# A change to a kernel

A Trainium2 kernel in raw Bass. Each change is traced through the code before it is run; then its result is given, and at the end why.

## The inputs

From the reference program:

~~~python
kernel_name = 'mk_macaron_d1_jaxref_r8_813a41'
~~~

The reference program's inputs, by name, type and shape:

~~~text
L0_attn_x: float32 [16, 512, 128]
L0_attn_Wq: float32 [128, 128]
L0_attn_bq: float32 [128]
L0_attn_Wk: float32 [128, 128]
L0_attn_bk: float32 [128]
L0_attn_Wv: float32 [128, 128]
L0_attn_bv: float32 [128]
L0_attn_Wo: float32 [128, 128]
L0_attn_bo: float32 [128]
L0_attn_head_mask: float32 [16]
L0_ffn_gate_w: float32 [8, 128]
L0_ffn_w_gate: float32 [8, 128, 176]
L0_ffn_w_up: float32 [8, 128, 176]
L0_ffn_w_down: float32 [8, 176, 128]
L0_ffn_sw_gate: float32 [128, 352]
L0_ffn_sw_up: float32 [128, 352]
L0_ffn_sw_down: float32 [352, 128]
~~~

## The kernel

This version passes the check below. Parts that the changes do not touch are left out, as marked.

~~~python
import concourse.bass as bass
from concourse import mybir
from contextlib import ExitStack
F32 = mybir.dt.float32
F32R = mybir.dt.float32r
BF16 = mybir.dt.bfloat16
U32 = mybir.dt.uint32
I32 = mybir.dt.int32
ALU = mybir.AluOpType
ACT = mybir.ActivationFunctionType
AX = mybir.AxisListType
P = 128
D = 128
E, F, FS = 8, 176, 352
STILES = -(-FS // P)
REST = F - P
S = 512
NT = S // P
NB = 16
NT2 = 2 * NT
NPAIR = NB // 2
TOKENS = NB * NT
XRING = 3
NSENT = 3
LATE = 2
SPACED = 4
SCATTERS = 2 * NT2
BLK = NT * P
SPARE = E - 1
NBLK = 2 * NB * S // BLK + SPARE
CAP = NB * S + BLK
# ... lines 32 to 43 left out
FIRST_USES = ("x", "q", "k", "v", "m0")
X_USES = ("first", "m1", "o3", "norm", "out", "m2", "o0", "v", "x", "m3", "o1", "q", "k", "m0", "o2", "last")
# ... lines 46 to 62 left out
    def step(self, n):
        return Turn(self.j, self.k + n)
    def of(self, dram):
        return dram[self.k] if isinstance(self.j, int) else dram[self.j * 2 + self.k]
def need(eng, sem, value):
    if isinstance(value, int) and value <= 0:
        return
    eng.wait_ge(sem, value)
def every_batch(eng, batch):
    for k in range(NB):
        batch(Turn(0, k), k == 0, k == NB - 1)
class Setup:
    OWN = 4
    LATE = 11
    def __init__(self, nc, ctx, w, dram, weights, mid):
        self.nc, self.w, self.dram, self.weights = nc, w, dram, weights
        sb = lambda name, shape, dt=F32: ctx.enter_context(nc.sbuf_tensor(name, shape, dt))
        sem = lambda name: nc.alloc_semaphore(name=name)
# ... lines 81 to 93 left out
        self.x_in = [(mid[:, k * NT:(k + 1) * NT, :], dram["x"].rearrange("b (p t) d -> b p t d", p=P)[k]) for k in range(NB)]
# ... lines 95 to 114 left out
    def load(self, sp):
        dram = self.dram
        for k in range(NB):
# ... lines 118 to 124 left out
    def load_later(self, sp):
# ... lines 126 to 135 left out
        for dst, name in ((w.bv, "bv"), (w.bo, "bo")):
            sp.dma_start(dst[:], dram[name].rearrange("(a n) -> a n", a=1)
                          .to_broadcast([P, dram[name].shape[0]])).then_inc(self.attn_loaded, 16)
# ... lines 139 to 154 left out
    def load_weights(self, act):
# ... lines 156 to 166 left out
        for dst, name in ((w.token, "token"), (w.region, "region")):
# ... lines 168 to 196 left out
    def masks(self, dve):
        dve.wait_ge(self.consts_loaded, 16 * 4)
        self.nc.vector.tensor_copy(self.w.earlier[:], self.mask_pair[:, 0, :])
        self.nc.vector.tensor_copy(self.w.ones[:], self.mask_pair[:, 1, :])
# ... lines 201 to 207 left out
    V = nc.vector
# ... lines 209 to 228 left out
class AttentionFront:
    NORM_STEPS = 3
    PACK_DMA = (2 * len(PRODUCTS) + MAX_PARTS) * 16
    def __init__(self, nc, ctx, w, stream, results, slots):
        self.nc, self.w = nc, w
        sb = lambda n, shape, dt=F32: ctx.enter_context(nc.sbuf_tensor(f"attn_{n}", shape, dt))
        sem = lambda n: ctx.enter_context(nc.semaphore(f"attn_{n}"))
        pair = lambda make, n, *a: [make(f"{n}{i}", *a) for i in range(2)]
        self.stream, self.both = stream, pair(sb, "both", [P, NT, 2, D])
        self.centred, self.xn = sb("centred", [P, NT, D]), sb("xn", [P, NT, D])
        self.xt, self.xt_high, self.xt_low = sb("xt", [P, S]), sb("xt_high", [P, S], F32R), sb("xt_low", [P, S], F32R)
        self.norm = NormBuffers(sb)
# ... lines 241 to 252 left out
    def fetch(self, pool, b, first, last):
        need(pool, self.collected, b.count(1, -1))
        for n in range(first, last):
            t, choice = divmod(n, 2)
            row = self.slots[:, b.k // 2, choice, b.par * NT + t:b.par * NT + t + 1]
            self.nc.gpsimd.indirect_dma_start(self.both[b.par][:, t, choice, :], None, self.results,
                                              bass.IndirectOffsetOnAxis(ap=row, axis=0))\
                .then_inc(self.both_loaded[b.par], 16)
# ... lines 261 to 270 left out
    def clear_max_rows(self, sp, b):
        for m in range(MAX_PARTS):
            sp.dma_start(self.w.pack["q"][b.par][max_row(m):P:ROWS, :, :].bitcast(F32),
                         self.w.zero_rows[:].unsqueeze(1).to_broadcast([QUAD, NQ, S])).then_inc(self.packed[b.par], 16)
# ... lines 275 to 310 left out
    def centre(self, pool, b):
        per_row = self.norm.mean[:].unsqueeze(2).to_broadcast([P, NT, D])
# ... lines 313 to 315 left out
    def root(self, pool, b):
        pool.wait_ge(self.var_ready, b.count(1, 1))
        self.nc.gpsimd.tensor_tensor(self.norm.rstd[:], self.norm.var_eps[:], self.w.minus_half[:, 0:NT], ALU.pow)\
            .then_inc(self.norm_step, 1)
    def scale(self, pool, b, turned):
        per_row = self.norm.rstd[:].unsqueeze(2).to_broadcast([P, NT, D])
# ... lines 322 to 332 left out
    def values(self, dve, bank, b, n):
        w = self.w
        dve.wait_ge(self.x_bank_filled, n + 1)
        self.nc.vector.tensor_tensor(w.values[b.par][:, :, :, 0:HD],
                                     bank[:].rearrange("p (t h d) -> p t h d", t=NT, d=HD),
                                     w.bv[:].rearrange("p (h d) -> p h d", d=HD).unsqueeze(1)
                                     .to_broadcast([P, NT, HEADS, HD]), ALU.add).then_inc(self.x_bank_drained, 1)
# ... lines 340 to 343 left out
class Gate:
    def __init__(self, nc, ctx, name):
        self.nc = nc
        sb = lambda n, shape, dt=F32: ctx.enter_context(nc.sbuf_tensor(f"{name}_{n}", shape, dt))
        wide = lambda n: sb(n, [P, NT2, E])
        narrow = lambda n: sb(n, [P, NT2])
        self.z, self.tanh, self.first, self.second = wide("z"), wide("tanh"), wide("first"), wide("second")
        self.exps, self.scores, self.place = wide("exps"), wide("scores"), wide("place")
        self.first_ranks, self.second_ranks = wide("first_ranks"), wide("second_ranks")
        self.by_first, self.by_second = wide("by_first"), wide("by_second")
        self.denominator, self.inverse = wide("denominator"), wide("inverse")
# ... lines 355 to 357 left out
        self.chosen = sb("chosen", [P, NT2, E], BF16)
        self.sent = sb("sent", [P, E])
        self.so_far = sb("so_far", [P, E], BF16)
def dispatch(nc, name, w, mid, queue, start=None, sent=None, kept=None):
    LAG, AHEAD = 2, 3
    with ExitStack() as ctx:
        sb = lambda n, shape, dt=F32: ctx.enter_context(nc.sbuf_tensor(f"{name}_{n}", shape, dt))
        pb = lambda n, shape=(P, S): ctx.enter_context(nc.psum_tensor(f"{name}_{n}", list(shape), F32))
        sem = lambda n: nc.alloc_semaphore(name=f"{name}_{n}")
        ring = lambda make, n, count, *a: [make(f"{n}{i}", *a) for i in range(count)]
        order = tuple(range(NPAIR)) if sent is None else (0,) + tuple(range(NSENT, NPAIR)) + tuple(range(1, NSENT))
        ROUTED = NPAIR if sent is None else NPAIR - NSENT
        BEGUN = FIRST = 0 if sent is None else 1
# ... lines 371 to 375 left out
        shifts_until = lambda j: j + 1 if sent is None else j + 1 if routed_pair(j) else 1
        uses_of = lambda i, until: len([j for j in range(FIRST, min(until, FIRST + ROUTED)) if j % XRING == i])
        rows = ring(sb, "rows", XRING, [P, NT2, RW])
# ... lines 379 to 387 left out
        over = sb("over", [P, E, NB])
        below = sb("below", [P, E, E])
        after, passed = sb("after", [P, NBLK, E]), sb("passed", [P, NBLK, E])
# ... lines 391 to 396 left out
        p_turn, p_route = pb("p_turn"), pb("p_route")
        moved, measured = sem("moved"), sem("measured")
        var_ready, rstd_ready, shift_ready = sem("var_ready"), sem("rstd_ready"), sem("shift_ready")
        normed, x_turned, xt_copied, xt_high_ready, xt_low_ready = (sem(n) for n in (
            "normed", "x_turned", "xt_copied", "xt_high_ready", "xt_low_ready"))
        logits_ready, z_ready, tanh_ready, routed = (sem(n) for n in ("logits_ready", "z_ready", "tanh_ready", "routed"))
        chosen_ready, ranked, rows_ready = sem("chosen_ready"), sem("ranked"), sem("rows_ready")
        so_far_ready = sem("so_far_ready")
        scattered = ring(sem, "scattered", XRING)
        gate_ready, up_ready, silu_ready, gated_ready = (sem(n) for n in (
            "gate_ready", "up_ready", "silu_ready", "gated_ready"))
        high_ready, low_ready, down_done = sem("high_ready"), sem("low_ready"), sem("down_done")
# ... lines 409 to 414 stand in the diff
        routed_pair = lambda j: FIRST <= j < FIRST + ROUTED
        block = ctx.enter_context(nc.Block())
        @block.sync
        def _(sp):
            if start:
                start.load(sp)
                start.load_later(sp)
            sp.dma_start(queue.rows[E * CAP:E * CAP + SPARE * BLK, :], queue.pad[E * BLK:(E + SPARE) * BLK, :]).then_inc(padded, 16)
            if start:
                start.store_pack(sp)
            sp.wait_ge(table_ready, 1)
            for e in range(E):
# ... lines 427 to 434 left out
        def _(pe):
# ... lines 436 to 449 left out
                k, f = divmod(n, STILES)
                m = swidth(f)
                pe.wait_ge(low_ready, n + 1)
                if f == 0:
                    need(pe, mid_ready, k - 1)
                three(p_y[k % 2][:], [a[0:m, f, :] for a in w.down], hid_high[n % 3][0:m, :], hid_low[n % 3][0:m, :],
                      f == 0, f == STILES - 1).then_inc(down_done, 1)
            def turn_y(k):
                pe.wait_ge(y_copied, k + 1)
                for t in range(NT):
                    last = nc.tensor.transpose(p_y[k % 2][:, t * P:(t + 1) * P], yt[:, t * P:(t + 1) * P], w.ident[:])
                last.then_inc(y_turned, 1)
            def turn_x(k):
                pe.wait_ge(normed, k + 1)
                need(pe, xt_copied, k)
                for t in range(NT):
                    at = k % 2 * NT + t
                    last = nc.tensor.transpose(p_turn[:, t * P:(t + 1) * P], rows[k // 2 % XRING][:, at, 0:D], w.ident[:])
# ... lines 468 to 474 stand in the diff
                                            start=True, stop=True)
                last.then_inc(logits_ready, 1)
            def rank(j):
# ... lines 478 to 487 stand in the diff
                pe.wait_ge(so_far_ready, ROUTED + 1 - BEGUN)
                nc.tensor.matmul(p_route[:, 0:E], w.ones[:], g.so_far[:], start=True, stop=True).then_inc(counted, 1)
            if start:
                start.constants_loaded(pe)
            for j in range(-2, SHARED + 1):
                for s in range(2 * STILES):
                    n = 2 * STILES * j + s
                    if start and n == 0:
                        start.shared_ready(pe)
                    if shared_pair(j):
                        gate_up(j, n)
                    if 0 <= n - LAG < TILES_ALL:
                        down(n - LAG)
                    if s == 0 and routed_pair(j + 1):
                        logits(j + 1)
                    if s == 2 and shared_pair(j - 1):
                        turn_y(2 * j - 1)
                    if s == 3 and turned_pair(j + 2):
                        turn_x(2 * j + 4)
                    if s == 4 and turned_pair(j + 2):
                        turn_x(2 * j + 5)
                    if s == 5 and shared_pair(j):
# ... lines 510 to 516 stand in the diff
            def silu_tile(n):
                m = swidth(n % STILES)
                act.wait_ge(gate_ready, n + 1)
                need(act, gated_ready, n - 1)
                nc.scalar.activation(silu[n % 2][0:m, :], p_gate[n % 2][0:m, :], ACT.Silu).then_inc(silu_ready, 1)
            def high_tile(n):
                m = swidth(n % STILES)
                act.wait_ge(gated_ready, n + 1)
                need(act, down_done, n - 2)
                nc.scalar.activation(hid_high[n % 3][0:m, :], hidden[n % 2][0:m, :], ACT.Copy).then_inc(high_ready, 1)
            def y_copy(k):
                act.wait_ge(down_done, (k + 1) * STILES)
# ... lines 529 to 540 left out
            def name_rows(j):
                if start and j == 0:
                    start.tables_loaded(act)
                nc.scalar.activation(rows[j % XRING][:, :, D], w.token[:, order[j] * NT2:(order[j] + 1) * NT2], ACT.Copy)\
                    .then_inc(moved, 1)
            def xt_copy(k):
                act.wait_ge(x_turned, k + 1)
                need(act, logits_ready, min(k // 2 - 1 - FIRST, ROUTED))
                need(act, xt_low_ready, k - 3)
                nc.scalar.activation(xt[k // 2 % 2][:, k % 2, :], p_turn[:], ACT.Copy).then_inc(xt_copied, 1)
            def xt_split(k):
                j = k // 2
                act.wait_ge(xt_copied, k + 1)
# ... lines 554 to 556 left out
            def tanh(j):
                act.wait_ge(z_ready, j + 1 - FIRST)
                nc.scalar.activation(g.tanh[:], g.z[:], ACT.Tanh, scale=0.5).then_inc(tanh_ready, 1)
            if start:
                start.load_weights(act)
            for j in range(-2, SHARED + 1):
                for s in range(2 * STILES):
                    n = 2 * STILES * j + s
                    if start:
                        start.high(act, n)
                    if shared_pair(j):
                        silu_tile(n)
                    if 0 <= n - 1 < TILES_ALL:
# ... lines 570 to 576 stand in the diff
                    if s == 1 and routed_pair(j + 2):
                        name_rows(j + 2)
                    if s == 2 and shared_pair(j - 1):
                        y_copy(2 * j - 1)
                    if s == 3 and turned_pair(j + 2):
                        xt_copy(2 * j + 4)
                        xt_split(2 * j + 4)
                    if s == 4 and turned_pair(j + 2):
                        xt_copy(2 * j + 5)
                        xt_split(2 * j + 5)
                    if s == 5 and shared_pair(j):
                        y_copy(2 * j)
        @block.gpsimd
        def _(pool):
            def root(j):
                here = slice(order[j] * NT2, (order[j] + 1) * NT2)
                pool.wait_ge(var_ready, j + 1 - FIRST)
                nc.gpsimd.tensor_tensor(moment["rstd"][:, here], moment["var_eps"][:, here], w.minus_half[:], ALU.pow)\
                    .then_inc(rstd_ready, 1)
            if start:
                start.clear(pool)
# ... lines 598 to 605 stand in the diff
                    for choice in range(2):
                        nc.gpsimd.indirect_dma_start(
                            queue.rows, bass.IndirectOffsetOnAxis(ap=queue.slots[:, order[j], choice, t:t + 1], axis=0),
                            rows[j % XRING][:, t, :], None).then_inc(scattered[j % XRING], 16)
        @block.vector
        def _(dve):
            V = nc.vector
            STEPS = 3
            def norm(j):
                here = slice(order[j] * NT2, (order[j] + 1) * NT2)
                m = {n: a[:, here] for n, a in moment.items()}
                if start:
                    start.x_loaded(dve, j)
                for t in range(order[j] * NT2, (order[j] + 1) * NT2):
                    last = V.bn_stats(stats[:, t, :], mid[:, t, :])
                last.then_inc(measured, 1)
                even_mean, even_m2, odd_mean, odd_m2 = (stats[:, here, i] for i in (1, 2, 4, 5))
                dve.wait_ge(measured, (j - FIRST) * STEPS + 1)
                V.tensor_tensor(m["mean_sum"], even_mean, odd_mean, ALU.add)
                V.tensor_tensor(m["mean_diff"], even_mean, odd_mean, ALU.subtract)
                V.tensor_tensor(m["m2"], even_m2, odd_m2, ALU.add).then_inc(measured, 1)
                dve.wait_ge(measured, (j - FIRST) * STEPS + 2)
                V.tensor_scalar(m["mean"], m["mean_sum"], 0.5, None, ALU.mult)
                V.scalar_tensor_tensor(m["diff2"], m["mean_diff"], 0.25, m["mean_diff"], ALU.mult, ALU.mult)
                V.tensor_scalar(m["var_within"], m["m2"], 1.0 / D, EPS, ALU.mult, ALU.add).then_inc(measured, 1)
                dve.wait_ge(measured, (j - FIRST) * STEPS + 3)
                V.tensor_tensor(m["var_eps"], m["diff2"], m["var_within"], ALU.add).then_inc(var_ready, 1)
            def shift(j):
                m = {n: a[:, order[j] * NT2:(order[j] + 1) * NT2] for n, a in moment.items()}
                dve.wait_ge(rstd_ready, j + 1 - FIRST)
# ... lines 636 to 645 left out
                m = swidth(n % STILES)
                dve.wait_ge(high_ready, n + 1)
                V.tensor_tensor(hid_low[n % 3][0:m, :], hidden[n % 2][0:m, :], hid_high[n % 3][0:m, :].bitcast(F32),
                                ALU.subtract).then_inc(low_ready, 1)
            def add_shared(k):
                dve.wait_ge(y_turned, k + 1)
                here = mid[:, batch_of(k) * NT:(batch_of(k) + 1) * NT, :]
                V.scalar_tensor_tensor(here, p_y[k % 2][:].rearrange("p (t d) -> p t d", d=D), 0.5, here,
                                       ALU.mult, ALU.add).then_inc(mid_ready, 1)
            def xt_rest(k):
                j = k // 2
                dve.wait_ge(xt_high_ready, k + 1)
                V.tensor_tensor(low_of(j)[:, k % 2, :], xt[j % 2][:, k % 2, :], high_of(j)[:, k % 2, :].bitcast(F32),
                                ALU.subtract).then_inc(xt_low_ready, 1)
            wide = lambda i: p_route[:, i * NT2 * E:(i + 1) * NT2 * E].rearrange("p (t e) -> p t e", e=E)
            narrow = lambda i: p_route[:, 7 * NT2 * E + i * NT2:7 * NT2 * E + (i + 1) * NT2]
            per_token = lambda a: a.unsqueeze(2).to_broadcast([P, NT2, E])
            steps = [0]
            def step(instruction):
                instruction.then_inc(routed, 1)
                steps[0] += 1
                dve.wait_ge(routed, steps[0])
            def route(j, part):
                r = j - FIRST
                z, z2, is_second, first_rank = wide(1), wide(2), wide(3), narrow(0)
                scores, denominator, inverse = g.scores[:], g.denominator[:], g.inverse[:]
                second_rank, total_inv, sum2_inv = g.second_rank[:], g.total_inv[:], g.sum2_inv[:]
                rank = w.rank[:, 0:1, :].to_broadcast([P, NT2, E])
                here = rows[j % XRING]
                if part == 0:
                    dve.wait_ge(logits_ready, r + 1)
                    need(dve, tanh_ready, r)
                    step(V.tensor_reduce(g.top[:], wide(0), AX.X, ALU.max))
                    V.tensor_tensor(z, wide(0), per_token(g.top[:]), ALU.subtract)
                    V.tensor_tensor(g.z[:], wide(0), per_token(g.top[:]), ALU.subtract).then_inc(z_ready, 1)
                    dve.wait_ge(z_ready, r + 1)
# ... lines 682 to 691 left out
                if part == 2:
                    need(dve, ranked, r)
                    V.tensor_tensor(g.chosen[:], g.first[:], g.second[:], ALU.add).then_inc(chosen_ready, 1)
# ... lines 695 to 706 left out
                if part == 4:
                    step(V.tensor_tensor(g.sum2[:], g.score1[:], g.score2[:], ALU.add))
                    step(V.tensor_scalar(g.sum2_eps[:], g.sum2[:], TOPK_EPS, None, ALU.add))
                    step(V.reciprocal(sum2_inv, g.sum2_eps[:]))
                    dve.wait_ge(normed, 2 * j + 2)
                    V.scalar_tensor_tensor(here[:, :, D + 2], g.score1[:], 0.5 * SCALE, sum2_inv, ALU.mult, ALU.mult)
                    V.scalar_tensor_tensor(here[:, :, D + 3], g.score2[:], 0.5 * SCALE, sum2_inv, ALU.mult, ALU.mult)
                    step(V.tensor_copy(here[:, :, D + 1], second_rank))
                if part == 5:
                    if start and j == 0:
                        start.tables_loaded(dve)
# ... lines 718 to 724 stand in the diff
                    V.tensor_reduce(queue.places[:, order[j], 0, :], g.by_first[:], AX.X, ALU.add)
                    step(V.tensor_reduce(queue.places[:, order[j], 1, :], g.by_second[:], AX.X, ALU.add))
                    V.tensor_copy(queue.slots[:, order[j]], queue.places[:, order[j]]).then_inc(rows_ready, 1)
            tables = [0]
            def table(instruction):
                instruction.then_inc(tabled, 1)
                tables[0] += 1
                dve.wait_ge(tabled, tables[0])
            def block_table():
                by_block = lambda a: a.unsqueeze(1).to_broadcast([P, NBLK, E])
                by_expert = lambda a: a.unsqueeze(2).to_broadcast([P, NBLK, E])
# ... lines 736 to 738 left out
                table(V.tensor_copy(counts[:], p_route[:, 0:E]))
                V.tensor_tensor(queue.pads_from[:], counts[:], w.region[:], ALU.add)
                table(V.tensor_tensor(over[:], counts[:].unsqueeze(2).to_broadcast([P, E, NB]),
                                      w.full_blocks[:].unsqueeze(1).to_broadcast([P, E, NB]), ALU.is_gt))
                table(V.tensor_reduce(blocks[:], over[:], AX.X, ALU.add))
                table(V.tensor_tensor(below[:], w.up_to[:], blocks[:].unsqueeze(1).to_broadcast([P, E, E]), ALU.mult))
# ... lines 745 to 759 left out
                table(V.scalar_tensor_tensor(moved_by[:], moved_by[:], float(BLK), w.region[:], ALU.mult, ALU.subtract))
                V.tensor_copy(moved_more[:, 0:1], moved_by[:, 0:1])
                table(V.tensor_tensor(moved_more[:, 1:E], moved_by[:, 1:E], moved_by[:, 0:E - 1], ALU.subtract))
                table(V.tensor_tensor(beyond[:], places.unsqueeze(2).to_broadcast([P, 2 * TOKENS, E]),
                                      w.region[:].unsqueeze(1).to_broadcast([P, 2 * TOKENS, E]), ALU.is_ge))
                table(V.tensor_tensor(beyond[:], beyond[:], moved_more[:].unsqueeze(1).to_broadcast([P, 2 * TOKENS, E]),
# ... lines 766 to 768 left out
            if start:
                norm(0)
                shift(0)
                start.masks(dve)
                norm(1)
                norm(2)
                V.memset(g.so_far[:], 0.0).then_inc(so_far_ready, 1)
            else:
                before = slice(0, NSENT * NT2)
                V.scalar_tensor_tensor(moment["shift"][:, before], moment["mean"][:, before], -1.0,
                                       moment["rstd"][:, before], ALU.mult, ALU.mult).then_inc(shift_ready, 1)
                norm(FIRST)
                shift(FIRST)
            for j in range(-2, SHARED + 1):
                for s in range(2 * STILES):
                    n = 2 * STILES * j + s
                    if start:
                        start.low(dve, n)
                    if shared_pair(j):
# ... lines 788 to 795 stand in the diff
                        add_shared(2 * j - 2)
                    if s == 4 and turned_pair(j + 2):
# ... lines 798 to 808 stand in the diff
    MEASURE = ((5, 0), (5, 1), (8, 0), (8, 1), (9, 0))
    ROUTE = ((2, 0, 1), (2, 1, 0), (2, 1, 1), (2, 5, 0), (2, 5, 1), (2, 8, 0), (2, 8, 1), (2, 9, 0), (2, 11, 0), (2, 11, 1),
             (3, 8, 0), (3, 8, 1), (3, 9, 0), (3, 11, 0), (3, 11, 1), (3, 12, 0), (3, 12, 1))
    PLACE = ((2, NQ * NT - 1, 1), (3, 0, 0), (3, 0, 1), (3, 1, 0), (3, 1, 1), (3, 5, 0))
    def at(self, k):
        return [(j, k - SPACED * j - 1) for j in range(NSENT) if 0 <= k - SPACED * j - 1 < self.STEPS]
    def side(self, k):
        return any(step in (1, 2) for _, step in self.at(k))
    def __init__(self, nc, ctx, w):
        self.nc, self.w = nc, w
        sb = lambda n, shape, dt=F32: ctx.enter_context(nc.sbuf_tensor(f"sent_{n}", shape, dt))
        sem = lambda n: ctx.enter_context(nc.semaphore(f"sent_{n}"))
        self.moment, self.stats, self.g = Moments(sb), sb("stats", [P, TOKENS, 6]), Gate(nc, ctx, "sent")
        self.rows = [sb(f"rows{i}", [P, NT2, RW]) for i in range(2)]
# ... lines 823 to 826 left out
        self.chosen_ready, self.so_far_ready, self.rows_ready = sem("chosen_ready"), sem("so_far_ready"), sem("rows_ready")
# ... lines 828 to 834 left out
        V, m = self.nc.vector, {n: a[:, self.here(k)] for n, a in self.moment.of.items()}
# ... lines 836 to 854 left out
    def normalise(self, pool, front, k):
        G, m, j = self.nc.gpsimd, {n: a[:, self.here(k)] for n, a in self.moment.of.items()}, k // 2
        pool.wait_ge(self.var_ready, k + 1)
        G.tensor_tensor(self.centred[:], front.stream[:, self.here(k), :], m["mean"].unsqueeze(2).to_broadcast([P, NT, D]),
# ... lines 859 to 862 left out
        G.tensor_tensor(self.rows[j % 2][:, k % 2 * NT:(k % 2 + 1) * NT, 0:D], self.centred[:],
                        m["rstd"].unsqueeze(2).to_broadcast([P, NT, D]), ALU.mult).then_inc(self.normed, 1)
# ... lines 865 to 874 left out
    def logits(self, pe, bank, n):
        pe.wait_ge(self.x_bank_drained, n)
        for t in range(NT2):
# ... lines 878 to 881 left out
    def rank(self, pe, bank, j, n):
        matmul, g = self.nc.tensor.matmul, self.g
        pe.wait_ge(self.chosen_ready, j + 1)
        pe.wait_ge(self.so_far_ready, j + 1)
        pe.wait_ge(self.x_bank_drained, n)
        ones, out = g.chosen[:].rearrange("p t e -> p (t e)"), bank[:, 0:NT2 * E]
        matmul(out, self.w.earlier[:], ones, start=True, stop=False)
        for t in range(1, NT2):
            matmul(bank[:, t * E:NT2 * E], self.w.ones[:], ones[:, 0:(NT2 - t) * E], start=False, stop=False)
        matmul(out, self.w.ones[:], g.so_far[:].unsqueeze(1).to_broadcast([P, NT2, E]), start=False, stop=True)\
# ... lines 892 to 895 left out
    def route(self, dve, bank, queue, j, part, n):
        V, g, w = self.nc.vector, self.g, self.w
        per_token = lambda a: a.unsqueeze(2).to_broadcast([P, NT2, E])
        rank = w.rank[:, 0:1, :].to_broadcast([P, NT2, E])
        z2, is_second = g.scores[:], g.place[:]
        first_rank, here = g.score1[:], self.rows[j % 2]
        need(dve, self.routed, self.steps)
        def step(instruction):
            instruction.then_inc(self.routed, 1)
            self.steps += 1
        if part == 0:
            logits = bank[:, 0:NT2 * E].rearrange("p (t e) -> p t e", e=E)
# ... lines 908 to 929 left out
        if part == 9:
            step(V.tensor_tensor(g.second[:], rank, per_token(g.second_rank[:]), ALU.is_equal))
            dve.wait_ge(self.routed, self.steps)
            V.tensor_tensor(g.chosen[:], g.first[:], g.second[:], ALU.add).then_inc(self.chosen_ready, 1)
# ... lines 934 to 948 left out
        if part == 16:
            V.tensor_copy(here[:, :, D + 1], g.second_rank[:])
            V.tensor_copy(here[:, :, D], w.token[:, j * NT2:(j + 1) * NT2]).then_inc(self.rows_ready, 1)
    def place(self, dve, bank, queue, j, part, n):
        V, g, w = self.nc.vector, self.g, self.w
        need(dve, self.placed, self.places)
        def step(instruction):
            instruction.then_inc(self.placed, 1)
            self.places += 1
        if part == 0:
            dve.wait_ge(self.x_bank_filled, n + 1)
            V.tensor_tensor(g.place[:], bank[:, 0:NT2 * E].rearrange("p (t e) -> p t e", e=E),
                            w.region[:].unsqueeze(1).to_broadcast([P, NT2, E]), ALU.add).then_inc(self.x_bank_drained, 1)
            step(V.tensor_reduce(g.sent[:], g.chosen[:].rearrange("p t e -> p e t"), AX.X, ALU.add))
        if part == 1:
            V.tensor_tensor(g.so_far[:], g.so_far[:], g.sent[:], ALU.add).then_inc(self.so_far_ready, 1)
            step(V.tensor_tensor(g.by_first[:], g.place[:], g.first[:], ALU.mult))
        if part == 2:
            step(V.tensor_tensor(g.by_second[:], g.place[:], g.second[:], ALU.mult))
# ... lines 968 to 971 left out
        if part == 5:
            V.tensor_copy(queue.slots[:, j], queue.places[:, j]).then_inc(self.rows_ready, 1)
    def scatter(self, pool, queue, j, first, last):
        pool.wait_ge(self.rows_ready, 2 * (j + 1))
# ... lines 976 to 980 left out
class Queue:
    def __init__(self, nc, ctx, name, rows, results, weights, pad):
# ... lines 983 to 987 left out
        self.slots, self.places = sb("slots", [P, NPAIR, 2, NT2], U32), sb("places", [P, NPAIR, 2, NT2])
        self.found_at = sb("found_at", [P, NPAIR, 2, NT2], U32)
def experts(nc, name, w, queue, fills=(), in_place=False):
    with ExitStack() as ctx:
        sb = lambda n, shape, dt=F32: ctx.enter_context(nc.sbuf_tensor(f"{name}_{n}", shape, dt))
        pb = lambda n, shape=(P, S): ctx.enter_context(nc.psum_tensor(f"{name}_{n}", list(shape), F32))
        sem = lambda n: nc.alloc_semaphore(name=f"{name}_{n}")
# ... lines 995 to 1150 left out
        def _(dve):
# ... lines 1152 to 1167 left out
            def scale(i):
# ... lines 1169 to 1172 left out
                V.tensor_tensor(y[i % 3][:], p_out[:].rearrange("p (t d) -> p t d", d=D),
                                weight[i % 4][:].unsqueeze(2).to_broadcast([P, NT, D]), ALU.mult).then_inc(y_ready, 1)
# ... lines 1175 to 1209 left out
def finish(nc, name, w, mid, queue, kept, dst):
    LAG = 2
    with ExitStack() as ctx:
        sb = lambda n, shape, dt=F32: ctx.enter_context(nc.sbuf_tensor(f"{name}_{n}", shape, dt))
        pb = lambda n, shape=(P, S): ctx.enter_context(nc.psum_tensor(f"{name}_{n}", list(shape), F32))
        sem = lambda n: ctx.enter_context(nc.semaphore(f"{name}_{n}"))
        ring = lambda make, n, count, *a: [make(f"{n}{i}", *a) for i in range(count)]
        RING = 8
        both = ring(sb, "both", RING, [P, NT, 2, D])
# ... lines 1219 to 1229 left out
        results = queue.results[0:2 * NB * S, :].rearrange("(b p t c) d -> b p t c d", p=P, t=NT, c=2)
        dst_b = dst.rearrange("(b p t) d -> b p t d", p=P, t=NT)
        x_of = lambda k: mid[:, k * NT:(k + 1) * NT, :]
        early = [k for k in range(NB) if k not in kept.BATCHES]
# ... lines 1234 to 1238 left out
        def _(sp):
# ... lines 1240 to 1244 left out
            for i in range(NB):
                if i + RING < NB:
# ... lines 1247 to 1249 left out
            sp.wait_ge(stored, 16 * NB)
# ... lines 1251 to 1303 left out
        def _(pool):
            for i in range(NB):
# ... lines 1306 to 1310 left out
        def _(dve):
# ... lines 1312 to 1340 left out
            for i in range(len(early), NB):
                result(i)
def attention(nc, w, front, sent, queue):
    UNITS = NQ * NT
    AHEAD = 8
# ... lines 1346 to 1350 left out
    with ExitStack() as ctx:
        sb = lambda n, shape, dt=F32: ctx.enter_context(nc.sbuf_tensor(f"attn_{n}", shape, dt))
        pb = lambda n, shape=(P, S): ctx.enter_context(nc.psum_tensor(f"attn_{n}", list(shape), F32))
        sem = lambda n: ctx.enter_context(nc.semaphore(f"attn_{n}"))
# ... lines 1355 to 1374 left out
        def there(b, n=0):
            return not isinstance(b.j, int) or b.k + n < NB
        absent = {k: () if sent.side(k) else ("first", "last") for k in range(NB)}
        absent[NB - 2] += ("x", "q", "k")
        absent[NB - 1] += ("v", "x", "q", "k", "m0")
        last_uses = len(FIRST_USES) + NB * len(X_USES) - sum(map(len, absent.values()))
        def uses(b, name):
            at = X_USES.index(name)
            missing = [(k, X_USES.index(u)) for k, names in absent.items() for u in names]
            return b.count(len(X_USES), len(FIRST_USES) + at - sum(m < (b.k, at) for m in missing))
        order = [("max", 0, n) for n in range(2 * AHEAD)]
        for k in range(NB):
            for n in range(PAIRS):
                order.append(("exp", k, n))
                ahead = k * PAIRS + n + 2 * AHEAD
                if ahead < NB * PAIRS:
                    order.append(("max", ahead // PAIRS, ahead % PAIRS))
        place = {pair_of_scores: at for at, pair_of_scores in enumerate(order)}
        def score_bank(kind, b, n):
            return p_score[place[kind, b.k, n] % len(p_score)]
        def bank_free(pe, kind, b, n):
            at = place[kind, b.k, n] - len(p_score)
# ... lines 1397 to 1401 left out
        def _(sp):
# ... lines 1403 to 1410 left out
            begin = Turn(0, 0)
            for n in range(len(PRODUCTS)):
                front.pack_block(sp, begin, "q", n)
                front.pack_block(sp, begin, "k", n)
            front.clear_max_rows(sp, begin)
            every_batch(sp, batch)
        @block.tensor
        def _(pe):
# ... lines 1419 to 1441 left out
            def times_values(b, u):
# ... lines 1443 to 1446 left out
                if u == 0:
                    first_batch = isinstance(b.j, int) and b.k == 0
                    pe.wait_ge(x_bank_drained, FIRST_USES.index("v") + 1 if first_batch
# ... lines 1450 to 1480 left out
            def batch(b, is_first, is_last):
                a, c = b.step(-1), b.step(1)
                for u in range(UNITS):
# ... lines 1484 to 1486 left out
                    ahead, v = (b, u + AHEAD) if u + AHEAD < UNITS else (c, u + AHEAD - UNITS)
                    if v == 0 and there(ahead):
                        pe.wait_ge(packed[ahead.par], ahead.half(PACK_DMA, PACK_DMA))
                    for half in range(2):
# ... lines 1491 to 1497 left out
                        elif u > 0:
                            times_values(b, u - 1)
                        elif not is_first:
# ... lines 1501 to 1511 left out
            def pieces(b, u, is_first, is_last):
# ... lines 1513 to 1515 left out
                if is_first:
                    if u == 2:
                        front.turn_x(pe, p_x, c, uses(b, "o3"))
                    if u == 3:
                        front.project_qk(pe, p_x, c, w.wq, uses(b, "norm"))
                    if u == 4:
                        front.project_qk(pe, p_x, c, w.wk, uses(b, "out"))
                else:
                    if u == 2:
                        turn_o(a, 3, uses(b, "o3"))
                    if u == 3:
                        turn_norm(uses(b, "norm"))
# ... lines 1528 to 1545 left out
                if u == 13 and there(c):
                    turn_max(c, 0, uses(b, "m0"))
                if u == 14:
                    turn_o(b, 2, uses(b, "o2"))
            begin, end = Turn(0, 0), Turn(0, NB - 1)
            front.turn_x(pe, p_x, begin, 0)
            front.project_qk(pe, p_x, begin, w.wq, 1)
            front.project_qk(pe, p_x, begin, w.wk, 2)
            front.project_v(pe, p_x, 3)
            pe.wait_ge(packed[0], PACK_DMA)
            for u in range(AHEAD):
                for half in range(2):
                    score_max(begin, u, half)
                if u == NT - 1:
                    turn_max(begin, 0, FIRST_USES.index("m0"))
# ... lines 1561 to 1566 left out
        def _(act):
# ... lines 1568 to 1589 left out
            def pieces(b, u, half, is_first):
# ... lines 1591 to 1599 left out
                if is_first:
# ... lines 1601 to 1603 left out
                    if now == (3, 1):
                        front.operand(act, p_x, c, "q", w.bq, uses(b, "norm"))
                        front.operand_high(act, c, "q", uses(b, "norm"))
# ... lines 1607 to 1613 left out
                if now == (3, 1) and not is_first:
                    copy_ot(uses(b, "norm"))
# ... lines 1616 to 1635 left out
                if now == (13, 1) and there(c):
                    copy_max(c, 0, uses(b, "m0"))
                if now == (14, 0) and there(e):
                    front.operand_high(act, e, "k", uses(b, "k"))
            begin, end = Turn(0, 0), Turn(0, NB - 1)
            front.x_copy(act, p_x, begin, 0)
            front.x_split(act, 0)
            front.operand(act, p_x, begin, "q", w.bq, 1)
            front.operand_high(act, begin, "q", 1)
            front.operand(act, p_x, begin, "k", w.bk, 2)
            front.operand_high(act, begin, "k", 2)
            copy_max(begin, 0, FIRST_USES.index("m0"))
# ... lines 1648 to 1651 left out
        def _(pool):
            G = nc.gpsimd
            def split_max(b, g, turned):
                out = max_parts[g % 2]
                pool.wait_ge(max_read, b.count(2 * UNITS, 2 * NT * (g + 1)))
                need(pool, x_bank_filled, turned)
                G.tensor_tensor(out[:, 0, :, :], neg_max[g % 2][:], w.zeros[:], ALU.add).then_inc(max_split, 1)
                pool.wait_ge(max_split, b.count(MAX_SPLIT * NQ, MAX_SPLIT * g + 1))
                G.tensor_tensor(out[:, 1, :, :], neg_max[g % 2][:], out[:, 0, :, :].bitcast(F32), ALU.subtract)\
                    .then_inc(max_split, 1)
            def pack_max(b, g, drained):
                pool.wait_ge(x_bank_drained, drained)
                n = QUAD * NT
                for m in range(MAX_PARTS):
                    nc.gpsimd.dma_start(pack["q"][b.par][max_row(m):P:ROWS, g, :].bitcast(F32),
                                  max_rows[g % 2][m * n:(m + 1) * n, :]).then_inc(max_packed[g % 2], 16)
            def send(b, first, last):
                for j, step in sent.at(b.k):
                    if step >= 4:
                        before = (step - 4) * NT2
                        sent.scatter(pool, queue, j, before + first, before + last)
            def add_bias(b):
                G.tensor_tensor(front.x_of(b), front.x_of(b), w.bo[:].unsqueeze(1).to_broadcast([P, NT, D]),
                                ALU.add).then_inc(bias_ready, 1)
            def batch(b, is_first, is_last):
                a, c, e, d = b.step(-1), b.step(1), b.step(2), b.step(3)
                split_max(b, 1, 0 if is_first else uses(a, "m3") + 1)
                if there(d):
                    front.fetch(pool, d, 0, 4)
                pack_max(b, 1, uses(b, "m1") + 1)
                if there(d):
                    front.fetch(pool, d, 4, 6 if b.par == 0 else 5)
                if is_first:
                    front.x_rest(pool, c)
                if there(e):
                    front.centre(pool, e)
                    front.root(pool, e)
# ... lines 1689 to 1692 left out
                split_max(b, 2, uses(a, "m0") + 1 if not is_first else FIRST_USES.index("m0") + 1)
                add_bias(b)
                pack_max(b, 2, uses(b, "m2") + 1)
                send(b, 0, 3)
                split_max(b, 3, uses(b, "m1") + 1)
                send(b, 3, 6)
                if there(d):
                    front.fetch(pool, d, *((6, 8), (5, 7))[b.par])
                pack_max(b, 3, uses(b, "m3") + 1)
# ... lines 1702 to 1706 left out
                if there(c):
                    split_max(c, 0, uses(b, "m2") + 1)
# ... lines 1709 to 1711 left out
                if there(d) and b.par == 1:
                    front.fetch(pool, d, 7, 8)
                if there(c):
                    pack_max(c, 0, uses(b, "m0") + 1)
                if there(e):
                    front.operand_low(pool, e, "k")
                if there(d):
                    front.collect(pool, G.tensor_tensor, d)
            begin, second, third = Turn(0, 0), Turn(0, 1), Turn(0, 2)
            front.fetch(pool, begin, 0, 8)
            front.fetch(pool, second, 0, 2)
            front.centre(pool, begin)
            front.root(pool, begin)
            front.scale(pool, begin, 0)
            front.fetch(pool, second, 2, 4)
            front.x_rest(pool, begin)
            front.fetch(pool, second, 4, 5)
            front.operand_low(pool, begin, "q")
# ... lines 1730 to 1741 stand in the diff
            V = nc.vector
            norm_stats, norm_var = statistics(nc, dve, front.x_of, front.norm, front.collected,
                                              front.stats_done, front.var_ready, front.norm_step,
                                              front.NORM_STEPS)
            def take_max(b, u, half):
                g, t = divmod(u, NT)
                n = 2 * u + half
                dve.wait_ge(max_tile, b.count(2 * UNITS, n + 1))
                if t == 0 and half == 0:
                    need(dve, max_split, b.count(MAX_SPLIT * NQ, MAX_SPLIT * (g - 1)))
                j = min(HALVES[half])
                V.tensor_reduce(neg_max[g % 2][:, j:j + 2, t], score_bank("max", b, n)[:], AX.X, ALU.max,
# ... lines 1754 to 1757 left out
            def normalise(b, g, n):
# ... lines 1759 to 1763 left out
                V.tensor_tensor(out, quads[:, :, :, 0:HD], sums_inv[:].unsqueeze(3)
                                .to_broadcast([P, NT, QUAD, HD]), ALU.mult).then_inc(x_bank_drained, 1)
            def send_pieces(b, now):
                for j, step in sent.at(b.k):
# ... lines 1768 to 1770 left out
                    for part in [p for p, at in enumerate(sent.ROUTE) if at == (step, *now)]:
                        sent.route(dve, p_x, queue, j, part, uses(b, "first"))
                    for part in [p for p, at in enumerate(sent.PLACE) if at == (step, *now)]:
                        sent.place(dve, p_x, queue, j, part, uses(b, "last") if step == 2 else 0)
# ... lines 1775 to 1779 left out
            def batch(b, is_first, is_last):
                c = b.step(1)
                for u in range(UNITS):
                    ahead, v = (b, u + AHEAD) if u + AHEAD < UNITS else (c, u + AHEAD - UNITS)
# ... lines 1784 to 1802 left out
                if now == (7, 1) and there(c):
                    copy_values(c, uses(b, "v"))
                if now == (10, 1):
                    normalise(b, 1, uses(b, "o1"))
                if now == (14, 1):
                    normalise(b, 2, uses(b, "o2"))
            begin, second, third, end = Turn(0, 0), Turn(0, 1), Turn(0, 2), Turn(0, NB - 1)
            sent.clear(dve)
            front.collect(dve, V.tensor_tensor, begin)
            norm_stats(begin)
            norm_var(begin)
            front.values(dve, p_x, begin, 3)
# ... lines 1815 to 1821 stand in the diff
                if u == AHEAD - 1:
                    front.collect(dve, V.tensor_tensor, third)
            every_batch(dve, batch)
            normalise(end, NQ - 1, last_uses)
            residual(end, last_uses + 2)
class Weights:
    def __init__(self, nc, ctx):
        sb = lambda name, shape, dt=F32: ctx.enter_context(nc.sbuf_tensor(name, shape, dt))
        both = lambda name, shape: [sb(f"{name}_high", shape, F32R), sb(f"{name}_low", shape, F32R)]
        self.gate, self.up = both("gate", [P, FS]), both("up", [P, FS])
        self.down = both("down", [P, STILES, D])
# ... lines 1833 to 1838 left out
        self.earlier, self.ones = sb("earlier", [P, P], BF16), sb("ones", [P, P], BF16)
        self.token, self.region = sb("token", [P, TOKENS]), sb("region", [P, E])
        self.full_blocks, self.up_to = sb("full_blocks", [P, NB]), sb("up_to", [P, E, E])
        self.block_no = sb("block_no", [P, NBLK])
        self.minus_half = sb("minus_half", [P, NT2])
# ... lines 1844 to 1852 left out
def program(nc, dram, out):
# ... lines 1854 to 1856 left out
    results = [internal("results0", [NBLK * BLK, D]), internal("results1", [2 * NB * S + (E + SPARE) * BLK, D])]
    y = out.rearrange("b s d -> (b s) d")
    with ExitStack() as ctx:
# ... lines 1860 to 1862 left out
        with nc.cleanup_on_exit():
            with ExitStack() as begin:
                start = Setup(nc, begin, w, dram, weights, stream)
# ... lines 1866 to 1879 left out
def kernel(**inputs):
# ... lines 1881 to 1893 left out
    arrays["masks"] = np.stack([np.triu(np.ones((P, P), np.float32), 1), np.ones((P, P), np.float32)], 1)
    b, p, t = np.meshgrid(np.arange(NB), np.arange(P), np.arange(NT), indexing="ij")
    arrays["token"] = (2 * (b * S + p * NT + t)).transpose(1, 0, 2).reshape(P, TOKENS).astype(np.float32)
    arrays["region"] = rows(np.arange(E) * CAP)
    arrays["full_blocks"] = rows(np.arange(NB) * BLK)
# ... lines 1899 to 1907 left out
    arrays["pad"][:, D] = 2 * NB * S + np.arange((E + SPARE) * BLK)
# ... lines 1909 to 1913 left out
    out = nc.dram_tensor("out", (NB, S, D), F32, kind="ExternalOutput").ap()
# ... lines 1915 to 1917 left out
~~~

## The check

Each version is built for the chip and then run in the instruction-level simulator with its race detector on. The run must end, and the outputs must be finite and agree with the reference within bounds. A version can fail by a data race, a semaphore race, a deadlock, NaN or inf, wrong values, a read of memory that it has not written, or a refusal by the build. The simulator fills memory that was never written with NaN and refuses most reads of bytes that still belong to an earlier tile.

## Change 1, to the kernel above

~~~diff
--- before.py
+++ after.py
@@ -409,6 +409,7 @@
         y_copied, y_turned, mid_ready = sem("y_copied"), sem("y_turned"), sem("mid_ready")
         counted, tabled, table_ready = sem("counted"), sem("tabled"), sem("table_ready")
         padded = sem("padded")
+        RANKS = 4 * NT2 * E
         TILES_ALL = 2 * SHARED * STILES
         shared_pair = lambda j: 0 <= j < SHARED
         turned_pair = lambda j: 0 <= j < NPAIR
@@ -468,7 +469,7 @@
                 last.then_inc(x_turned, 1)
             def logits(j):
                 pe.wait_ge(xt_copied, 2 * j + 2)
-                need(pe, rows_ready, j - FIRST)
+                need(pe, z_ready, j - FIRST)
                 for t in range(NT2):
                     half, cols = t // NT, slice(t % NT * P, (t % NT + 1) * P)
                     last = nc.tensor.matmul(p_route[:, t * E:(t + 1) * E], xt[j % 2][:, half, cols], w.gate_w[:],
@@ -478,10 +479,11 @@
                 pe.wait_ge(chosen_ready, j + 1 - FIRST)
                 need(pe, so_far_ready, j + 1 - FIRST - BEGUN)
                 ones = g.chosen[:].rearrange("p t e -> p (t e)")
-                out = p_route[:, 0:NT2 * E]
+                out = p_route[:, RANKS:RANKS + NT2 * E]
                 nc.tensor.matmul(out, w.earlier[:], ones, start=True, stop=False)
                 for t in range(1, NT2):
-                    nc.tensor.matmul(p_route[:, t * E:NT2 * E], w.ones[:], ones[:, 0:(NT2 - t) * E], start=False, stop=False)
+                    nc.tensor.matmul(p_route[:, RANKS + t * E:RANKS + NT2 * E], w.ones[:], ones[:, 0:(NT2 - t) * E],
+                                     start=False, stop=False)
                 nc.tensor.matmul(out, w.ones[:], g.so_far[:].unsqueeze(1).to_broadcast([P, NT2, E]),
                                  start=False, stop=True).then_inc(ranked, 1)
             def count():
@@ -510,7 +512,7 @@
                         turn_y(2 * j)
                     if s == 4 and routed_pair(j + 1):
                         rank(j + 1)
-                    if (j, s) == (FIRST + ROUTED - 1, 0):
+                    if (j, s) == (FIRST + ROUTED - 1, 2):
                         count()
         @block.scalar
         def _(act):
@@ -570,7 +572,7 @@
                         high_tile(n - 1)
                     if s == 0 and turned_pair(j + 2):
                         norm_apply(2 * j + 4)
-                    if s == 1 and routed_pair(j + 1):
+                    if s == (1 if j < 0 else 2) and routed_pair(j + 1):
                         tanh(j + 1)
                     if s == 1 and turned_pair(j + 2):
                         norm_apply(2 * j + 5)
@@ -598,8 +600,8 @@
             for j in range(FIRST, FIRST + AHEAD):
                 root(j)
             for j in range(FIRST, FIRST + ROUTED):
-                if j > FIRST and routed_pair(j + AHEAD - 1):
-                    root(j + AHEAD - 1)
+                if routed_pair(j + AHEAD):
+                    root(j + AHEAD)
                 pool.wait_ge(rows_ready, j + 1 - FIRST)
                 pool.wait_ge(moved, j + 1 - FIRST)
                 for t in range(NT2):
@@ -718,7 +720,7 @@
                     dve.wait_ge(ranked, r + 1)
                     need(dve, scattered[j % XRING], SCATTERS * 16 * uses_of(j % XRING, j))
                     V.tensor_reduce(g.sent[:], g.chosen[:].rearrange("p t e -> p e t"), AX.X, ALU.add)
-                    step(V.tensor_tensor(g.place[:], wide(0), w.region[:].unsqueeze(1).to_broadcast([P, NT2, E]), ALU.add))
+                    step(V.tensor_tensor(g.place[:], wide(4), w.region[:].unsqueeze(1).to_broadcast([P, NT2, E]), ALU.add))
                     V.tensor_tensor(g.so_far[:], g.so_far[:], g.sent[:], ALU.add).then_inc(so_far_ready, 1)
                     V.tensor_tensor(g.by_first[:], g.place[:], g.first[:], ALU.mult)
                     step(V.tensor_tensor(g.by_second[:], g.place[:], g.second[:], ALU.mult))
@@ -788,8 +790,12 @@
                         gated_tile(n)
                     if 0 <= n - 1 < TILES_ALL:
                         low_tile(n - 1)
-                    if routed_pair(j + 1):
-                        route(j + 1, s)
+                    if s == 0 and routed_pair(j) and j > 0:
+                        route(j, 5)
+                    if j == -1 and routed_pair(0):
+                        route(0, s)
+                    elif s > 0 and routed_pair(j + 1):
+                        route(j + 1, s - 1)
                     if s == 3 and shared_pair(j - 1):
                         add_shared(2 * j - 1)
                     if s == 0 and shared_pair(j - 1):
@@ -798,11 +804,11 @@
                         xt_rest(2 * j + 4)
                     if s == 5 and turned_pair(j + 2):
                         xt_rest(2 * j + 5)
-                    if s == 2 and routed_pair(j + 3) and j + 3 >= (3 if start else FIRST + 1):
-                        norm(j + 3)
+                    if s == 2 and routed_pair(j + 4) and j + 4 >= (3 if start else FIRST + 1):
+                        norm(j + 4)
                     if s == 4 and routed_pair(j + 3) and j + 3 > FIRST:
                         shift(j + 3)
-                    if (j, s) == (FIRST + ROUTED - 1, 1):
+                    if (j, s) == (FIRST + ROUTED - 1, 3):
                         block_table()
 class Sent:
     STEPS = 6
@@ -1730,12 +1736,13 @@
             front.operand_low(pool, begin, "k")
             front.fetch(pool, second, 5, 8)
             front.fetch(pool, third, 0, 4)
+            split_max(begin, 0, 0)
+            front.fetch(pool, third, 4, 6)
+            pack_max(begin, 0, FIRST_USES.index("m0") + 1)
             front.centre(pool, second)
             front.root(pool, second)
             front.scale(pool, second, 1)
-            front.fetch(pool, third, 4, 8)
-            split_max(begin, 0, 0)
-            pack_max(begin, 0, FIRST_USES.index("m0") + 1)
+            front.fetch(pool, third, 6, 8)
             every_batch(pool, batch)
         @block.vector
         def _(dve):
@@ -1815,7 +1822,7 @@
             for u in range(AHEAD):
                 for half in range(2):
                     take_max(begin, u, half)
-                if u == 1:
+                if u == NT - 1:
                     front.collect(dve, V.tensor_tensor, second)
                     norm_stats(second)
                     norm_var(second)
~~~

### Trace

1. Hunks in order.
 - `RANKS = 4 * NT2 * E` is added, with NT2 = 8 and E = 8, so RANKS = 256.
 - `logits` waits on `z_ready` instead of `rows_ready`, both at `j - FIRST`.
 - `rank` writes `p_route` columns 256 to 319 instead of 0 to 63.
 - `count` moves from s 0 to s 2, on `so_far_ready`, `counted` and `p_route`.
 - ACT `tanh` moves to s 2 for j >= 0.
 - Pool runs `root(j + AHEAD)`, one pair earlier.
 - Part 5 of `route` reads `wide(4)`.
 - The DVE schedule changes: part 5 of pair j runs at loop j, s 0; parts 0 to 4 of pair j+1 run at s 1 to 5; pair 0 keeps six steps at j = -1.
 - `norm` runs at j+4, and `block_table` at s 3.
 - In attention, Pool's `split_max`/`pack_max` of the first batch come before `centre(second)`, the fetches of `third` are regrouped, and the DVE statistics of `second` move from u 1 to u NT-1 = 3.

2. Columns. `wide(i)` covers 64i to 64i+63, so `wide(4)` is 256 to 319, exactly the new rank region. `z`, `z2` and `is_second` are `wide(1..3)`, columns 64 to 255, and `narrow(0)` starts at 448. No printed name overlaps the ranks. The shifted matmul covers RANKS + 8t to RANKS + 64, width 64 - 8t, matching `ones[:, 0:(NT2 - t) * E]`. `p_route` is [128, 512] F32, 2 KiB per partition: one whole bank.

3. Does a `start=True` of `logits` spoil an open rank group? Bits are cleared over the whole bank, but PE issues all of `rank(j)` before the next `logits`, and matmuls complete in program order. Each logits matmul is a group of its own. Sums stay right.

4. Norm and root counts, first dispatch (FIRST 0, ROUTED 8). DVE runs `norm(0..2)` ahead of the loop, then `norm(3)` at j = -1, s 2, and `norm(7)` at j = 3. Pool runs `root(0..2)`, then at index 0 `root(3)`, needing `var_ready` 4 from j = -1. It then waits for `rows_ready` 1, from j = -1, s 5. `shift(3)` at j = 0, s 4 needs `rstd_ready` 4, which is available. At index 4 `root(7)` needs norm from j = 3, before `rows_ready` 5 at j = 4, s 0. No cycle. With FIRST 1 and ROUTED 5, `norm(1)` is ahead, `norm(2)` at j = -2, `norm(3)` at -1, `norm(4)` at 0, `norm(5)` at 1. Pool has `root(1..3)` first, then `root(4)` at index 1. `shift(2)` at j = -1, s 4 finds `rstd_ready` 2. Closed.

5. Parts and waits. At j = 3: PE runs `logits(4)` at s 0; DVE part 0 at s 1 waits for it; ACT `tanh(4)` at s 2 waits for `z_ready` from DVE s 1; part 2 at DVE s 3 sets `chosen_ready`; PE `rank(4)` at s 4 waits for it and for `so_far_ready` 5, supplied by the memset plus part 5 of pairs 0 to 3. Part 5 of pair 4 follows at j = 4, s 0. On the last trip, part 5 of pair 7 is at j = 7, s 0, `count` at s 2 waits for `so_far_ready` 9, and `block_table` at s 3 reads after `counted`. Every producer is earlier than its consumer. The next rank write cannot overtake the `wide(4)` read, because `so_far_ready` follows the read into `g.place` on DVE.

6. Attention front. Pool's `split_max(begin, 0, 0)` needs 2 * NT = 8 max tiles; DVE takes u 0 to 3 before it turns to `collect(second)`, so the eighth arrives. PE's `turn_max` at u 3 follows the split, ACT's `copy_max` gives bank drain 5, and `pack_max` goes on. `centre(second)` then meets statistics from DVE u 3, whose fetch `(second, 5, 8)` was issued before. `collect(third)` at u 7 needs `fetch(third, 6, 8)`, which depends on u 3 statistics and on the earlier x-bank turn. No cycle appears; the bodies of `scale` and `collect` are partly left out.

7. What did the old wait of `logits` order? `need(pe, rows_ready, j - FIRST)` held PE until part 5 of pair j-1 had finished, including its `p_route` read. The new line `need(pe, z_ready, j - FIRST)` holds it only until part 0. Is there another chain? `rank(j-1)` precedes `logits(j)` on PE and waits for `chosen_ready`, so parts 0 and 1, and part 2 up to the `chosen` write, are ordered. Part 3 is left out; the printed part 4 uses SBUF only. Part 5 remains.

8. Take loop j = 3, s 0, n = 18 with STILES = 3. PE issues `gate_up(3, 18)`, `down(16)`, `logits(4)`. `logits(4)` waits for `xt_copied` 10 and `z_ready` 4, the latter set by part 0 of pair 3 at j = 2, s 1. `down(16)` waits for `low_ready` 17, from DVE step 17, before part 5 of pair 3. DVE at step 18 issues `gated_tile(18)`, `low_tile(17)`, then part 5 of pair 3: `V.tensor_tensor(g.place[:], wide(4), ...)`. It waits on `ranked` and `scattered`. `gated_tile(18)` can only tie it to `gate_up(18)`, ahead of `logits(4)` on PE.

9. So does anything order PE's write of columns 0 to 63 against DVE's read of columns 256 to 319? No printed wait does, in either direction. Byte ranges are disjoint, so no value is overwritten. Yet both lie in one bank and all four quadrants. The Trainium skill's page on PSUM says that two engines must not access the same bank and quadrant at once, even at disjoint columns, that the hardware does not arbitrate, and that readers get wrong data. Both instructions are released around the same step, so an overlap is likely.

10. Does the first trip show it? `logits(1)` at j = 0, s 0 needs only `z_ready` 1, while part 5 of pair 0 was issued at j = -1, s 5: unordered too, though less close. From j = 1 on, both sit at s 0 on every trip up to pair 7.

11. Weighing. Columns, counts, accumulation and queue orders hold; no deadlock was found. The one fault is the unordered pair in the `p_route` bank, created by dropping `rows_ready`. Separate columns cure an address overlap but not a bank conflict. The forecast is a data race of the PSUM bank kind; the remaining chance of passing is that the detector compares byte ranges only or that the two never meet in time.

Verdict before the run: it fails with a data race (chance of passing: 33 in 100).

### Result

The version failed with a data race.

~~~text
PsumBankConflict: PSUM bank conflict (core 0): DVE READ(send1_p_route) and the earlier PE WRITE(send1_p_route) both use PSUM bank 7, partitions 0-31, and nothing orders them: the earlier instruction is PE instruction #47 and engine DVE is only synchronized with PE instructions through #33.
Prior Instruction I-269 :  PE Matmult out=[dt.float32@send1_p_route_set+56:[[512, 128], [1, 8]]] in=[dt.float32@gate_w_set:[[8, 128], [1, 8]], dt.float32@send1_xt1_set+896:[[1024, 128], [1, 128]]] start_tensor_calc=True stop_tensor_calc=True tile_size=(128, 128) tile_position=(0, 0)  update:S[send1_logits_ready]++1
Current Instruction I-2363 : DVE TensorTensor out=[dt.float32@send1_place_set:[[64, 128], [1, 64]]] in=[dt.float32@send1_p_route_set+256:[[512, 128], [1, 64]], dt.float32@region_set:[[8, 128], [0, 8], [1, 8]]] op=AluOpType.add  update:S[send1_routed]++1
~~~

## Trying a fix

Steps 7 to 10 found it. DVE's read at `send1_p_route+256` meets PE #47, likely the last matmul of `logits(1)`; #33 is likely the end of `rank(0)`. `z_ready` covers only part 0. `logits` must wait for the `wide(4)` read; `so_far_ready` follows it and precedes `rows_ready`.

~~~diff
--- before.py
+++ after.py
@@ -470,5 +470,5 @@
             def logits(j):
                 pe.wait_ge(xt_copied, 2 * j + 2)
-                need(pe, z_ready, j - FIRST)
+                need(pe, so_far_ready, j + 1 - FIRST - BEGUN)
                 for t in range(NT2):
                     half, cols = t // NT, slice(t % NT * P, (t % NT + 1) * P)
~~~

The `so_far` add follows the completed `g.place` step, so the wait orders `logits(j)` behind part 5 of pair j-1 in both dispatches. Counts match those of `rank`: memset plus j when BEGUN is 0, j-1 when it is 1. The PE work that part 5 needs is all earlier, so no cycle appears. The wait also implies the old `z_ready` one. What remains is a fault hidden by this one, in the moved norms, the roots or the attention prologue, whose bodies are partly left out. Chance of passing: 85 in 100.

The patched version passed the check.

The pass confirms that the added order removes the reported pair without a deadlock; the patched version was not run on a chip. The patch cures the fault and gives up the overlap of `logits(j)` with part 5's rank read; the other moves stay. With FIRST 0 the printed PE calls up to `rank(0)` count 8 + 8 + 8 + 9 = 33 instructions, so #33 ends `rank(0)`; only the tie of #47 to `logits(1)` rests on the left-out `gate_up`, which must issue six for it. The forecast's "whose bodies are partly left out" does not fit dispatch's `norm` and `root`, which are printed whole.

## Why change 1 failed

The rule is that a PE write and a VectorE read of one PSUM bank and quadrant must be ordered even at disjoint columns. It comes from the message and from the Trainium skill's PSUM page. Before the change, the wait for `rows_ready` in `logits` kept them apart. On a chip, a read that overlaps the write in time mostly gets wrong data by that page (not run).

The trace in hindsight. The forecast was right. Steps 7 and 9 decided it: the lost `rows_ready` wait, and one bank despite separate columns. Step 10's "needs only `z_ready` 1" leaves out the wait of `logits(1)` for `xt_copied` 4, which does not order the pair either. The message settles step 11's doubt whether the detector compares byte ranges only: it reports banks. It likely names step 10's first trip, not the j = 3 trip walked in step 8. Step 7 left part 3 open and step 6 left `scale` and `collect` open, all on left-out lines; the patched version's pass showed no fault there. Step 9's "an overlap is likely" was a guess about timing; the message shows only that nothing orders the pair.

To carry over. When a PE wait is weakened because a result moved to other columns of the same PSUM tile, check every remaining VectorE or ScalarE access of that bank, in the quadrants that the PE write touches, against the PE write now released earlier; disjoint columns do not separate them.
